# A change to a kernel

A Trainium2 kernel in raw Bass. Each change is traced through the code before it is run; then its result is given, and at the end why.

## The inputs

From the reference program:

~~~python
kernel_name = 'mk_adj_resnorm_d4_adj_64_c667c9'
~~~

The reference program's inputs, by name, type and shape:

~~~text
x: float32 [8, 2048, 64]
adj: float32 [2048, 2048]
L0_gnn_embedding: float32 [2048, 16]
L0_gnn_weight: float32 [16, 3, 64, 64]
L0_gnn_bias: float32 [16, 64]
L1_gnn_a: float32 [128, 1]
L2_gnn_W: float32 [64, 64]
L2_gnn_b: float32 [64]
L3_gnn_intervention_value: float32 [1, 64]
L3_gnn_W1: float32 [64, 128]
L3_gnn_b1: float32 [64]
L3_gnn_W2: float32 [64, 64]
L3_gnn_b2: float32 [64]
~~~

## The kernel

This version passes the check below. Parts that the changes do not touch are left out, as marked.

~~~python
import numpy as np
import concourse.bass as bass
from concourse import mybir
from contextlib import ExitStack
F32 = mybir.dt.float32
F16 = mybir.dt.float16
I32 = mybir.dt.int32
ALU = mybir.AluOpType
ACT = mybir.ActivationFunctionType
AX = mybir.AxisListType
RED = bass.bass_isa.ReduceOp
NT = 16
B, C, D = 8, 64, 16
# ... lines 14 to 17 left out
EDGE = 64.0
LAM = 64.0
DV = 5
(cZ, cW2, cWL, cTot, cQmax, cNQmin, cX, cQmin, cV0, cSV, cKG0, cIV, cC0, cC1, cT0, cT1, cT2, cT3, cCW, cFin,
 cEz, cIQ, cHB, cFirst) = range(24)
cNM, cNG, cRho, cRho64, cIRho = 24, 26, 28, 30, 32
cSG, cISG, cKG = 36, 40, 44
# ... lines 25 to 38 left out
        + [("R", jt) for jt in range(9, 13)]
        + [("E1", 0), ("E1", 1), ("R", 13), ("E1", 2), ("E1", 3), ("R", 14), ("R", 15), ("dg",)]
        + pieces("P1", 0) + [("E1", 4), ("E1", 5), ("wm",), ("E1", 6), ("E1", 7), ("E1", 8)]
        + pieces("P1", 1) + [("nb",), ("wn",), ("E1", 9), ("dx", 0), ("t1", 0), ("dx", 1), ("t1", 1), ("dx", 2)]
        + [("xs", 0), ("xs", 1)]
        + pieces("P1", 2) + [("t1", 2), ("dx", 3), ("t1", 3), ("E1", 10), ("bounds",), ("xs", 2)]
        + pieces("P1", 3)[0:3] + pieces("P2", 0) + [("E2", 0), ("P1", 3, 3), ("E1", 11)])
def middle_order():
    after = {}
    def at(u, t, *steps):
        after.setdefault((u, t), []).extend(steps)
    for c in range(NC):
        for j in range(4):
            at(4 * c + j + 1, 1, ("sq", 0, c, j))
        u = 4 * c + 4
        at(u, 2, ("var", 0, c))
        at(u, 3, ("rs", 0, c), ("apply", 0, c, 0), ("apply", 0, c, 1))
        at(u, 4, ("apply", 0, c, 2), ("apply", 0, c, 3), ("sum", c))
        if c == 3:
            u += 4
        at(u + 1, 1, ("mean", c), ("row_a", c))
        at(u + 1, 3, ("row_b", c))
        for j in range(4):
            at(u + 2, j, ("addrow", c, j))
            at(u + 2, j + 1, ("sq", 1, c, j))
        at(u + 3, 0, ("var", 1, c))
        at(u + 3, 1, ("rs", 1, c), ("apply", 1, c, 0), ("split", c, 0))
        for j in (1, 2, 3):
            at(u + 3, j + 1, ("apply", 1, c, j), ("split", c, j))
# ... lines 68 to 74 stand in the diff
        if u in (1, 2, 5, 6):
            v = {1: 4, 2: 5, 5: 6, 6: 7}[u]
            beside += pieces("P1", v) + [("E1", 8 + v)]
        beside += pieces("P2", u + 1) + [("E2", u + 1)] if u < 15 else pieces("P", 0) + [("E", 0)]
        each = len([x for x in beside if x[0][0] == "P"]) // 4
        for t in range(4):
            n = 0
            while beside and (n < each or beside[0][0][0] == "E"):
                n += beside[0][0][0] == "P"
                order.append(beside.pop(0))
            order += [("Z", u, t), ("add", u, t)]
            order += after.pop((u, t), [])
            if c < 3 and j < 2:
                v = 4 * (c + 1) + 2 * j + t // 2
                order.append(("dx" if t % 2 == 0 else "t1", v))
        order += after.pop((u, 4), [])
    return order, after
def last_order(after):
    order = []
    late = {}
    def at(k, *steps):
        late.setdefault(k, []).extend(steps)
    for (u, t) in sorted(after):
# ... lines 98 to 117 stand in the diff
            for j in range(4):
                at(16 * p + 4 * c + 6 + j, ("G", p + 1, c, j))
    at(4, ("rows",))
    for it in range(NT):
        at(6 + 2 * it, ("chk", it))
    at(39, ("flags",))
    for c in range(NC):
        late[48 + 4 * c].insert(0, ("fin", c))
    for k in range(max(late) + 1):
        if k == 47:
            order.append(("branch",))
        order += late.get(k, [])
        if 0 < k < 64:
            order += pieces("P", k) + [("E", k)]
    return order
MIDDLE, _rest = middle_order()
TAIL = last_order(_rest)
_cut = TAIL.index(("branch",))
BEFORE, AFTER = MIDDLE + TAIL[:_cut], TAIL[_cut + 1:]
def gnn_kernel(nc, x_in, at_in, a_in, embt_in, sm_in, bx_in, w0_in, a12_in, w0bb_in, out):
    ctx = ExitStack()
    with ctx:
        def sb(name, shape, dt):
            return ctx.enter_context(nc.sbuf_tensor(name, shape, dt))
        def sem(name):
            return ctx.enter_context(nc.semaphore(name))
        Bm = sb("Bm", [128, NT, N], F16)
        S = sb("S", [128, 2, NT, BC], F16)
        T = sb("T", [128, NC, 2, N], F16)
        X = sb("X", [128, NT, BC], F32)
# ... lines 148 to 150 left out
        SM = sb("SM", [128, 1041], F32)
        hat = sb("hat", [128, 2, 6, 128], F16)
        dg = sb("dg", [128, NT, 128], F16)
        i16 = sb("i16", [128, 128], F16)
        ones = sb("ones", [128, 128], F32)
# ... lines 156 to 161 left out
        cs = sb("cs", [128, 56], F32)
# ... lines 163 to 169 left out
        rmax, cnt, nr, sg1, q64, q1, cw, r64, tmp16, cw2 = (ra[:, k, :] for k in range(10))
        rows = SM[:, 0:256].rearrange("p (k c) -> p k c", c=C)
        emb = SM[:, 256:512].rearrange("p (t d) -> p t d", d=D)
        BD = SM[:, 512:1024].rearrange("p (k n) -> p k n", n=128)
# ... lines 174 to 180 left out
        s_bm, s_xhi, s_xlo, s_xm, s_cnt, s_xsum, s_xl, s_xc = (
            sem(f"s_{k}") for k in ("bm", "xhi", "xlo", "xm", "cnt", "xsum", "xl", "xc"))
        s_xa = sem("s_xa")
# ... lines 184 to 187 left out
        s_nbm, s_nb, s_b2b, s_wm, s_wmc, s_abs, s_wn, s_wnc, s_hs, s_hh, s_hl = (
# ... lines 189 to 191 left out
        s_fl, s_flr, s_cw, s_tot, s_flag, s_vc = (sem(f"s_{k}") for k in ("fl", "flr", "cw", "tot", "flag", "vc"))
        s_p2, s_u2h, s_u2, s_sc, s_zp, s_za, s_ab, s_add = (
# ... lines 194 to 196 left out
        s_sq, s_red, s_var, s_sd, s_rs = (sem(f"s_{k}") for k in ("sq", "red", "var", "sd", "rs"))
        s_n = [sem(f"s_n{k}") for k in range(4)]
# ... lines 199 to 215 left out
        def col(k):
            return cs[:, k:k + 1]
        def grid(ap, n=C):
            return ap.rearrange("p (b c) -> p b c", c=n)
        def each_b(ap64):
            return ap64.unsqueeze(1).broadcast_to([128, B, C])
# ... lines 222 to 228 left out
        def xpart(c, j):
            return X[:, 4 * j:4 * j + 4, chunk(c)]
# ... lines 231 to 247 left out
        Y = [T3[:, 1024 + 128 * k:1152 + 128 * k] for k in range(3)]
# ... lines 249 to 251 left out
        XS = BD[:, :, :].rearrange("p k n -> p (k n)")
        CR = flatR[:, 4224:4480].rearrange("p (k c) -> p k c", c=C)
        rk = flatR[:, 4480:4544].rearrange("p (k t) -> p k t", t=NT)
        xs = hat[:, 0, 0:2, :].rearrange("p k n -> p (k n)").bitcast(F32).rearrange("p (t b) -> p t b", b=B)
        wsum = ROW[:, 0, 64:128]
        embt = [T3[64 * h:64 * h + D, 0:1024] for h in range(2)]
        nbias = [T3[64 * h:64 * h + D, 1024:1024 + C] for h in range(2)]
# ... lines 259 to 272 left out
        GN = {x[1:]: n for n, x in enumerate(y for y in TAIL if y[0] == "G")}
# ... lines 274 to 289 left out
        def take_banks():
            held = {1: (s_u1, 12), 2: (s_u1, 11), 3: (s_wmc, 1), 4: (s_nb, 1), 5: (s_nb, 2), 6: (s_wnc, 1), 7: (s_wnc, 2)}
            for steps, banks in ((HEAD, (3, 4, 5, 6, 7)), (MIDDLE, (1,)), (TAIL, (3, 4, 5, 6, 7))):
# ... lines 293 to 299 left out
                for step in steps:
# ... lines 301 to 305 left out
                    elif kind in ("W", "D", "F"):
                        done = ({"W": s_y2, "D": s_dl, "F": s_y3}[kind], 4 * step[1] + step[2] + 1)
                    elif kind == "G":
                        done = (s_ut, GN[step[1:]] + 1)
                    else:
                        continue
# ... lines 312 to 325 left out
        SQN, SQPREV, VARN, RSN = {}, {}, {}, {}
        def norm_key(x):
            return (3, *x[1:]) if x[0][-1] == "3" else x[1:]
        def number_norms():
            held = {}
            for x in MIDDLE + TAIL:
                if x[0] == "sq":
# ... lines 333 to 337 left out
                elif x[0] in ("rs", "rs3"):
                    RSN[norm_key(x)] = len(RSN)
# ... lines 340 to 343 left out
        def st_part(L, c, j, k):
            if L == 3:
                return ST[:, 2 + j % 2, k, 0:8]
            return ST[:, (c % 2) + (2 if L == 1 else 0), k, :]
        def sync_head(e):
# ... lines 349 to 351 left out
            def pair(m):
                if m >= 3:
                    e.wait_ge(s_bm, 2 * m - 4)
                h, t = divmod(2 * m, NT)
                e.dma_start(flatR[:, 2048 * (m % 3):2048 * (m % 3) + 2048].rearrange("p (t i) -> p t i", t=2),
                            atr[:, h, t:t + 2, :]).then_inc(s_ring[m % 3], 16)
# ... lines 358 to 362 left out
            pair(1)
            tiles_of_x(3)
            pair(2)
            e.dma_start(w0, w0_in).then_inc(s_w0, 16)
            pair(3)
# ... lines 368 to 370 left out
            pair(4)
            pair(5)
            for h in range(2):
                e.dma_start(T3[64 * h:64 * h + D, 0:1024 + C], embt_in[D * h:D * h + D, :]).then_inc(s_embed, 16)
            tiles_of_x(5)
            for m in range(6, NT):
                pair(m)
# ... lines 378 to 382 left out
        def sync_fast(e):
            for u in range(16):
                c, j = divmod(u, 4)
                e.wait_ge(s_n[3], u + 1)
                e.dma_start(orr[:, c, 4 * j:4 * j + 4, :], xpart(c, j)).then_inc(s_out, 16)
# ... lines 388 to 397 left out
        def by_weight(e, o, c, j, kind):
            for k in range(4):
# ... lines 400 to 402 left out
                e.matmul(ok, th, hat[:, 0, kind, :], start=True, stop=False)
                e.matmul(ok, tl, hat[:, 0, kind, :], start=False, stop=False)
                m = e.matmul(ok, th, hat[:, 1, kind, :], start=False, stop=True)
# ... lines 406 to 444 left out
        def tensor_head(e):
# ... lines 446 to 463 left out
            for step in HEAD:
# ... lines 465 to 478 left out
                elif kind == "wm":
# ... lines 480 to 482 left out
                    e.matmul(bank(3)[:, 0:128], BX[:, 2, :], BD[:, 0, :], start=True, stop=True)
                    e.matmul(bank(3)[:, 128:256], BX[:, 2, :], BD[:, 2, :], start=True, stop=True)
                    e.matmul(bank(3)[:, 256:320], b2b, BD[0:64, 0, 0:64], start=True, stop=False)
                    e.matmul(bank(3)[:, 256:320], b2b, BD[0:64, 2, 0:64], start=False, stop=True).then_inc(s_wm, 1)
                elif kind == "wn":
                    e.wait_ge(s_u1, 7)
                    e.wait_ge(s_abs, 1)
                    e.matmul(bank(6), ones[:, :], ABS, start=True, stop=True).then_inc(s_wn, 1)
                    e.wait_ge(s_u1, 8)
                    e.matmul(bank(7)[:, 0:256], ones[:, :], ABX, start=True, stop=True).then_inc(s_wn, 1)
# ... lines 493 to 496 left out
        def tensor_steps(e, steps):
            for step in steps:
# ... lines 499 to 533 left out
                elif kind == "mean":
                    o = pe_aux(e, step)
                    e.wait_ge(s_sum, step[1] + 1)
                    e.matmul(o, ones[:, :], XS, start=True, stop=True).then_inc(s_mean, 1)
                elif kind == "P":
# ... lines 539 to 549 left out
                    if q < 3:
                        continue
# ... lines 552 to 557 left out
                    else:
                        kd = min(p - 1, 1)
                        e.matmul(o, hat[:, 0, kd, :], T[:, c, 0, block(j)], start=False, stop=False)
                        e.matmul(o, hat[:, 0, kd, :], T[:, c, 1, block(j)], start=False, stop=False)
                        m = e.matmul(o, hat[:, 1, kd, :], T[:, c, 0, block(j)], start=False, stop=True)
                    m.then_inc(s_p, 1)
                elif kind == "W":
# ... lines 565 to 567 left out
                    e.wait_ge(s_hl, 1)
                    by_weight(e, o, c, j, 5).then_inc(s_w, 1)
                elif kind == "D":
# ... lines 571 to 574 left out
                elif kind == "G":
                    p, c, j = step[1:]
                    o = pe_aux(e, step)
                    if p == 1:
                        e.wait_ge(s_hl, 3)
# ... lines 580 to 588 left out
        def scalar_head(e):
# ... lines 590 to 597 left out
            for step in HEAD:
# ... lines 599 to 608 left out
                elif kind == "wn":
                    e.wait_ge(s_hs, 1)
                    fn(hat[:, 0, 4, :], BX[:, 0, :], ACT.Copy, scale=col(cW2))
                    fn(hat[:, 0, 5, :], BX[:, 1, :], ACT.Copy, scale=col(cWL)).then_inc(s_hh, 1)
# ... lines 613 to 618 left out
        def act_e1(e, n):
# ... lines 620 to 624 left out
            elif n in (12, 14):
                e.wait_ge(s_xc, 4 * (n - 10))
            e.activation(T[:, c, 0, block(j)], bank(b), ACT.Copy, scale=1.0 / EDGE).then_inc(s_u1h, 1)
        def act_e2(e, u):
            e.wait_ge(s_p2, u + 1)
            if u >= 3:
                e.wait_ge(s_zp, 8 * (u - 2))
            e.activation(U2[:, u % 3, 0, :], bank(0), ACT.Copy, scale=1.0 / EDGE).then_inc(s_u2h, 1)
        def act_dx(e, u):
            c, j = divmod(u, 4)
            e.wait_ge(s_dxm, u + 1)
            if c >= 2:
                e.wait_ge(s_zp, 32 * (c - 1))
            else:
                e.wait_ge(s_bm, 2 * NT)
            e.activation(DX[:, c % 2, 0, block(j)], bank(aux_bank["dx", u]), ACT.Copy,
                         scale=1.0 / EDGE).then_inc(s_dxh, 1)
        def act_t1(e, u):
            c, j = divmod(u, 4)
            e.wait_ge(s_t1e, u + 1)
            e.wait_ge(s_dxm, u + 1)
            e.activation(spart(0, c, j), four(t1buf(u)), ACT.Copy).then_inc(s_t1h, 1)
        def scalar_steps(e, steps):
            def fn(o, i, f, **kw):
                return e.activation(o, i, f, **kw)
            for step in steps:
                kind = step[0]
                if kind == "E1":
                    act_e1(e, step[1])
                elif kind == "dx":
                    act_dx(e, step[1])
                elif kind == "t1":
# ... lines 657 to 663 stand in the diff
                           scale=cs[:, cRho64 + t:cRho64 + t + 1]).then_inc(s_hh, 1)
                elif kind == "Z":
                    u, t = step[1:]
                    c, j = divmod(u, 4)
                    n4, it = 4 * u + t, 4 * j + t
                    if n4:
                        e.wait_ge(s_ab, n4)
                    for g in range(2):
                        e.wait_ge(s_acc[0], 5 * n4 + (3, 5)[g])
                        e.wait_ge(s_acc[1], 5 * n4 + (2, 5)[g])
                        ps = zpair(2 * n4 + g)
                        for d in range(DV, 8):
                            fn(grid(AT[:, 3 * g + d - DV, :]), ps[:, :, d, :], ACT.Copy,
                               scale=emb[:, it, 8 * g + d:8 * g + d + 1]).then_inc(s_za, 1)
                elif kind == "sq":
                    L, c, j = step[1:]
                    u = 4 * c + j
                    if L == 0:
                        e.wait_ge(s_add, 4 * u + 4)
                    else:
                        e.wait_ge((None, s_y1, s_y2, s_y3)[L], u + 1)
                    if SQPREV[L, c, j] is not None:
                        e.wait_ge(s_red, SQPREV[L, c, j] + 1)
                    fn(four(sq_buf(L, c, j)), xpart(c, j), ACT.Square).then_inc(s_sq, 1)
                elif kind in ("var", "var3"):
                    L, c, j = (*norm_key(step), 0)[:3]
                    e.wait_ge(s_var, VARN[norm_key(step)] + 1)
                    fn(st_part(L, c, j, 1), st_part(L, c, j, 2), ACT.Sqrt).then_inc(s_sd, 1)
                elif kind == "row_a":
                    e.wait_ge(s_neg, step[1] + 1)
                    fn(ROW[:, 1, :], ROW[:, 1, :], ACT.Exp).then_inc(s_exp, 1)
                elif kind == "split":
                    c, j = step[1:]
                    e.wait_ge(s_p2, 4 * c + 4)
                    e.wait_ge(s_n[1], 4 * c + j + 1)
                    fn(spart(0, c, j), xpart(c, j), ACT.Copy).then_inc(s_sh, 1)
                elif kind == "E":
# ... lines 701 to 704 left out
                    if p == 0:
                        fn(T[:, c, 0, block(j)], bank(product_bank(k)), ACT.Copy, scale=1.0 / EDGE).then_inc(s_zh, 1)
                    else:
# ... lines 708 to 710 left out
                        if p == 1:
                            e.wait_ge(s_sc, 1)
                        else:
                            e.wait_ge(s_kg, 4 * (p - 2) + c + 1)
                        fn(RT[kk % 3], bank(product_bank(k)), ACT.Relu,
                           scale=col(cKG0) if p == 1 else col(cKG + c)).then_inc(s_gt, 1)
                elif kind == "v0":
                    c, j = step[1:]
                    e.wait_ge(s_p, 4 * c + 4)
                    e.wait_ge(s_n[2], 4 * c + j + 1)
                    if j == 0:
                        e.wait_ge(s_vt, 2 * c + 2)
                        e.wait_ge(s_sc, 1)
                        fn(stile(0, 0, c), V0T, ACT.Copy, scale=col(cSV))
                        fn(S[:, 0, 1:4, chunk(c)], X[:, 1:4, chunk(c)], ACT.Copy, scale=col(cSV)).then_inc(s_vh, 1)
                    else:
                        fn(spart(0, c, j), xpart(c, j), ACT.Copy, scale=col(cSV)).then_inc(s_vh, 1)
                elif kind == "D":
                    c, j = step[1:]
                    e.wait_ge(s_d, 4 * c + j + 1)
                    fn(T[:, c, 0, block(j)], bank(aux_bank[step]), ACT.Copy, scale=1.0 / EDGE).then_inc(s_dh, 1)
                elif kind == "G":
# ... lines 733 to 748 left out
        def ts(e, o, i, s1, s2, o1, o2=None):
            if o2 is None:
                return e.tensor_scalar(o, i, s1, None, o1)
            return e.tensor_scalar(o, i, s1, s2, o1, o2)
        def stt(e, o, a, s, b, f, g):
            return e.scalar_tensor_tensor(out=o, in0=a, scalar=s, in1=b, op0=f, op1=g)
        def red(e, o, i, f, absolute=False, negate=False):
            return e.tensor_reduce(o, i, op=f, axis=AX.X, apply_absolute_value=absolute, negate=negate)
        def lo_half(e, o, ps, hi, done):
            stt(e, o, ps, 1.0 / EDGE, hi, ALU.mult, ALU.subtract).then_inc(done, 1)
# ... lines 759 to 765 left out
        def dve_t1(e, u):
# ... lines 767 to 770 left out
            e.tensor_tensor(four(t1buf(u)), four(bank(aux_bank["t1", u])),
                            rmax[:, 4 * j:4 * j + 4].unsqueeze(2).broadcast_to([128, 4, 128]),
# ... lines 773 to 783 left out
        def vector_head(e):
# ... lines 785 to 787 left out
            def weights(jt):
                if jt == 6:
                    e.wait_ge(s_small, 16)
                    vc(ts(e, rmax, diag, 1.0 / 512, 1.0, ALU.max, ALU.min))
                    vc(e.reciprocal(q1, rmax))
                    vc(ts(e, q1, q1, 8388608.0, None, ALU.add))
                    vc(ts(e, q1, q1, -8388608.0, None, ALU.add))
                    ts(e, q64, q1, EDGE, None, ALU.mult).then_inc(s_q, 1)
# ... lines 796 to 799 left out
                elif jt == 9:
# ... lines 801 to 803 left out
                    vc(e.tensor_tensor(bx4, bx4, wsum[:, 48:52].unsqueeze(2).broadcast_to([128, 4, C]), ALU.add))
                    vc(red(e, wsum[:, 52:54], rows[:, 0:2, :], ALU.add))
                    vc(ts(e, wsum[:, 52:54], wsum[:, 52:54], -1.0 / C, None, ALU.mult))
                    vc(e.tensor_tensor(bc[:, :, :], rows[:, 0:2, :],
                                       wsum[:, 52:54].unsqueeze(2).broadcast_to([128, 2, C]), ALU.add))
                    vc(ts(e, bc[:, :, :], bc[:, :, :], LAM, None, ALU.mult))
                    ts(e, b2b, ones[0:64, :], b2c, None, ALU.mult).then_inc(s_b2b, 1)
# ... lines 811 to 813 left out
                elif jt == 13:
                    e.wait_ge(s_embed, 32)
                    for h in range(2):
                        p = slice(64 * h, 64 * h + D)
                        vc(red(e, wsum[p, 54:55], nbias[h], ALU.add))
                        vc(ts(e, wsum[p, 54:55], wsum[p, 54:55], -1.0 / C, None, ALU.mult))
                        m = e.tensor_tensor(nbias[h], nbias[h], wsum[p, 54:55].broadcast_to([D, C]), ALU.add)
# ... lines 821 to 823 left out
                    red(e, col(cIV), rows[:, 2, :], ALU.max, True)
                    red(e, col(cC0), rows[:, 3, :], ALU.max, True)
            e.wait_ge(s_const, 5)
            for jt in range(NT):
# ... lines 828 to 831 left out
                ts(e, Bm[:, jt, 0:1024], half[jt % 6], 0.0, EDGE, ALU.not_equal, ALU.mult).then_inc(s_bm, 1)
                e.wait_ge(s_xhi, jt + 1)
                stt(e, S[:, 1, jt, :], X[:, jt, :], SX, S[:, 0, jt, :], ALU.mult, ALU.subtract).then_inc(s_xlo, 1)
                weights(jt)
            for step in HEAD:
                kind = step[0]
                if kind == "R":
                    n = NT + step[1]
                    e.wait_ge(s_ring[n // 2 % 3], 16 * (n // 6 + 1))
                    ts(e, Bm[:, step[1], 1024:2048], half[n % 6], 0.0, EDGE, ALU.not_equal, ALU.mult).then_inc(s_bm, 1)
                elif kind == "wz":
# ... lines 843 to 845 left out
                    e.reciprocal(col(cZ), col(cZ)).then_inc(s_wz, 1)
                elif kind == "wlo":
                    e.wait_ge(s_whi, 1)
                    stt(e, WZ[:, 1, :, :].rearrange("p k n -> p (k n)"), w0, col(cZ),
                        WZ[:, 0, :, :].rearrange("p k n -> p (k n)"), ALU.mult, ALU.subtract).then_inc(s_wlo, 1)
# ... lines 851 to 858 left out
                elif kind == "wm":
                    e.wait_ge(s_wm, 1)
                    vc(e.tensor_tensor(c1row[:, :], bank(3)[:, 256:320], rows[:, 3, :], ALU.add))
                    e.tensor_copy(BD[:, 1::2, :], bank(3)[:, 0:256].rearrange("p (k n) -> p k n", n=128)).then_inc(s_wmc, 1)
                    red(e, col(cC1), c1row[:, :], ALU.max, True)
                    bx2 = BX[:, 0:2, :].rearrange("p k n -> p (k n)")
                    stt(e, ABX, bx2, -1.0, bx2, ALU.mult, ALU.max)
                    e.wait_ge(s_wmc, 1)
                    bd4 = BD[:, :, :].rearrange("p k n -> p (k n)")
                    stt(e, ABS, bd4, -1.0, bd4, ALU.mult, ALU.max).then_inc(s_abs, 1)
                elif kind == "wn":
                    e.wait_ge(s_wn, 1)
                    red(e, cs[:, cNM:cNM + 4], bank(6).rearrange("p (k n) -> p k n", n=128), ALU.max).then_inc(s_wnc, 1)
                    e.wait_ge(s_wn, 2)
                    red(e, cs[:, cW2:cW2 + 2], bank(7)[:, 0:256].rearrange("p (k n) -> p k n", n=128),
                        ALU.max).then_inc(s_wnc, 1)
                    e.wait_ge(s_wnc, 2)
                    vc(ts(e, cs[:, cW2:cW2 + 2], cs[:, cW2:cW2 + 2], 1e-30, 1.0 / 16384, ALU.max, ALU.mult))
                    vc(ts(e, col(cFin), col(cW2), LAM, None, ALU.mult))
                    e.reciprocal(cs[:, cW2:cW2 + 2], cs[:, cW2:cW2 + 2]).then_inc(s_hs, 1)
                    e.wait_ge(s_hh, 1)
                    stt(e, hat[:, 1, 4, :], BX[:, 0, :], col(cW2), hat[:, 0, 4, :], ALU.mult, ALU.subtract)
                    stt(e, hat[:, 1, 5, :], BX[:, 1, :], col(cWL), hat[:, 0, 5, :], ALU.mult, ALU.subtract).then_inc(s_hl, 1)
                elif kind == "dx":
                    dve_dx(e, step[1])
                elif kind == "t1":
                    dve_t1(e, step[1])
                elif kind == "E2":
                    dve_e2(e, step[1])
                elif kind == "bounds":
                    vc(e.tensor_tensor(tmp16, q1, rmax, ALU.mult))
                    vc(ts(e, tmp16, tmp16, -1.0, None, ALU.add))
                    red(e, fl[:, 0:1], tmp16, ALU.max, True)
                    red(e, fl[:, 1:2], q1, ALU.max)
                    red(e, fl[:, 2:3], q1, ALU.min, negate=True)
                    e.wait_ge(s_xm, NT)
                    red(e, fl[:, 3:4], xm[:, :], ALU.max).then_inc(s_fl, 1)
                    vc(e.tensor_tensor(emb[:, :, :], emb[:, :, :], rmax.unsqueeze(2).broadcast_to([128, NT, D]), ALU.mult))
                    vc(ts(e, emb[:, :, :], emb[:, :, :], col(cEz), None, ALU.mult))
# ... lines 898 to 903 stand in the diff
                    dve_e1(e, step[1])
                elif kind == "xs":
                    dve_xs(e, step[1])
                elif kind == "dx":
                    dve_dx(e, step[1])
                elif kind == "t1":
                    dve_t1(e, step[1])
                elif kind == "E2":
                    u = step[1]
# ... lines 913 to 918 stand in the diff
                    fc(ts(e, pair(cRho64), pair(cNG), 1e-30, None, ALU.max))
                    fc(e.reciprocal(pair(cRho64), pair(cRho64)))
                    fc(ts(e, pair(cRho64), pair(cRho64), col(cQmin), 1.5, ALU.mult, ALU.mult))
                    fc(ts(e, pair(cRho), pair(cNM), 1e-30, 1.0 / 400, ALU.max, ALU.mult))
                    fc(e.reciprocal(pair(cRho), pair(cRho)))
# ... lines 924 to 956 stand in the diff
                    n4, it = 4 * u + t, 4 * j + t
                    xv, yv = grid(X[:, it, chunk(c)]), grid(Y[n4 % 3])
                    if c == 0:
                        e.wait_ge(s_xc, it + 1)
                    for g in range(2):
                        e.wait_ge(s_zp, 2 * n4 + g + 1)
                        ps = zpair(2 * n4 + g)
                        for d in range(DV):
                            k, i = (5 * g + d) % 2, (5 * g + d) // 2
                            w = emb[:, it, 8 * g + d:8 * g + d + 1]
                            if i:
                                e.wait_ge(s_acc[k], 5 * n4 + i)
                            if k == 1 and i == 0:
                                if n4 >= 3:
                                    e.wait_ge(s_add, n4 - 2)
                                m = ts(e, yv, ps[:, :, d, :], w, None, ALU.mult)
                            else:
                                v = (xv, yv)[k]
                                m = stt(e, v, ps[:, :, d, :], w, v, ALU.mult, ALU.add)
                            m.then_inc(s_acc[k], 1)
                elif kind == "sq":
                    L, c, j = step[1:]
                    o = st_part(L, c, j, 0)
                    e.wait_ge(s_sq, SQN[L, c, j] + 1)
                    red(e, o if L == 3 else o[:, 8 * j:8 * j + 8], grid(sq_buf(L, c, j)), ALU.add).then_inc(s_red, 1)
                elif kind == "var":
                    L, c = step[1:]
                    e.wait_ge(s_red, SQN[L, c, 3] + 1)
                    if L < 2 and c >= 2:
                        e.wait_ge(s_n[L], 4 * (c - 1))
                    elif L == 2:
                        e.wait_ge(*((s_n[0], 12 + 4 * c) if c < 2 else (s_n[2], 4 * (c - 1))))
                    a, b = ((1 / 64 / 4096, 1e-5 / 4096), (1 / 64 / 4096, 1e-5), (1 / 64 / 4096, 1e-5))[L]
                    ts(e, st_part(L, c, 0, 2), st_part(L, c, 0, 0), a, b, ALU.mult, ALU.add).then_inc(s_var, 1)
                elif kind == "var3":
                    c, j = step[1:]
                    u = 4 * c + j
                    e.wait_ge(s_red, SQN[3, c, j] + 1)
                    e.wait_ge(*((s_n[1], 16) if u < 2 else (s_n[3], u - 1)))
                    ts(e, st_part(3, c, j, 2), st_part(3, c, j, 0), 1 / 64, 1e-5 * 4096, ALU.mult, ALU.add).then_inc(s_var, 1)
                elif kind in ("rs", "rs3"):
                    L, c, j = (*norm_key(step), 0)[:3]
                    e.wait_ge(s_sd, VARN[norm_key(step)] + 1)
                    s0, s1, s2 = (st_part(L, c, j, k) for k in range(3))
                    fc(e.reciprocal(s1, s1))
                    fc(e.tensor_tensor(s0, s1, s1, ALU.mult))
# ... lines 1003 to 1009 stand in the diff
                    r = st_part(L, c, j, 2)[:, 8 * j:8 * j + 8].rearrange("p (t b) -> p t b", b=2)
                    e.tensor_tensor(v, v, r.unsqueeze(3).broadcast_to([128, 4, 2, C]), ALU.mult).then_inc(s_n[L], 1)
                elif kind == "row_a":
                    c = step[1]
                    e.wait_ge(s_mean, c + 1)
                    if c:
                        e.wait_ge(s_y1, 4 * c)
                    red(e, ROW[:, 0, :], bank(aux_bank["mean", c]).rearrange("p (t d) -> p d t", d=128),
                        ALU.add).then_inc(s_msum, 1)
                    e.wait_ge(s_msum, c + 1)
                    ts(e, ROW[:, 1, :], ROW[:, 0, :], 1 / LAM / N, 0.0, ALU.mult, ALU.min).then_inc(s_neg, 1)
                    fc(ts(e, ROW[:, 0, :], ROW[:, 0, :], 1 / LAM / N, 0.0, ALU.mult, ALU.max))
                elif kind == "row_b":
                    c = step[1]
                    row = grid(ROW[:, 0, :])
                    e.wait_ge(s_exp, c + 1)
                    fc(stt(e, ROW[:, 0, :], ROW[:, 1, :], -1.0, ROW[:, 0, :], ALU.add, ALU.add))
                    fc(red(e, wst[:, :], row, ALU.add))
                    fc(ts(e, wst[:, :], wst[:, :], -1.0 / C, None, ALU.mult))
                    fc(e.tensor_tensor(row, row, wst[:, :].unsqueeze(2).broadcast_to([128, 2, C]), ALU.add))
                    ts(e, ROW[:, 0, :], ROW[:, 0, :], LAM, None, ALU.mult).then_inc(s_row, 1)
                elif kind == "E":
                    k = step[1]
                    p, u = divmod(k, 16)
                    c, j = divmod(u, 4)
                    hi = T[:, c, 0, block(j)]
                    if p == 0:
                        e.wait_ge(s_zh, k + 1)
# ... lines 1038 to 1045 left out
                elif kind == "W":
# ... lines 1047 to 1050 left out
                    e.wait_ge(s_sc, 1)
                    for i in range(4):
                        t = 4 * j + i
                        v = X[:, t, chunk(c)]
                        m = stt(e, v, ps[:, 128 * i:128 * i + 128], cw[:, t:t + 1], v, ALU.mult, ALU.add)
                    m.then_inc(s_y2, 1)
                elif kind == "v0":
                    c, j = step[1:]
                    e.wait_ge(s_vh, 4 * c + j + 1)
                    if j == 0:
                        stt(e, stile(1, 0, c), V0T, col(cSV), stile(0, 0, c), ALU.mult, ALU.subtract)
                        stt(e, S[:, 1, 1:4, chunk(c)], X[:, 1:4, chunk(c)], col(cSV), S[:, 0, 1:4, chunk(c)],
                            ALU.mult, ALU.subtract).then_inc(s_vl, 1)
                    else:
                        stt(e, spart(1, c, j), xpart(c, j), col(cSV), spart(0, c, j), ALU.mult, ALU.subtract).then_inc(s_vl, 1)
                elif kind == "D":
# ... lines 1067 to 1069 left out
                elif kind == "G":
# ... lines 1071 to 1075 left out
                    for i in range(4):
                        t = 4 * j + i
                        m = stt(e, grid(UT[n % 3][:, 128 * i:128 * i + 128]),
                                grid(bank(aux_bank[step])[:, 128 * i:128 * i + 128]), r64[:, t:t + 1],
                                CR[:, c:c + 1, :].broadcast_to([128, 2, C]), ALU.mult, ALU.add)
# ... lines 1081 to 1085 left out
                elif kind == "step":
                    p, c = step[1:]
                    sG, iG = cs[:, cSG + c:cSG + c + 1], cs[:, cISG + c:cISG + c + 1]
                    e.wait_ge(s_gmr, 4 * (p - 1) + c + 1)
                    fc(e.tensor_tensor(col(cT0), gmr[:, c, 1:2], iG, ALU.mult))
                    fc(e.tensor_tensor(col(cT1), col(cT0), col(cIQ), ALU.mult))
                    fc(ts(e, col(cT1), col(cT1), col(cNG + 1), col(cC1), ALU.mult, ALU.add))
                    fc(ts(e, col(cT1), col(cT1), fr[:, 1:2], None, ALU.mult))
                    fc(stt(e, col(cT0), col(cT0), col(cNM + 1), col(cT1), ALU.mult, ALU.add))
                    fc(ts(e, col(cT0), col(cT0), 1e-10, 1.0 / 30000, ALU.max, ALU.mult))
                    fc(ts(e, CR[:, c, :], c1row[:, :], sG, col(cRho + 1), ALU.mult, ALU.mult))
                    fc(e.reciprocal(sG, col(cT0)))
                    fc(ts(e, cs[:, cKG + c:cKG + c + 1], sG, iG, col(cIRho + 1), ALU.mult, ALU.mult))
                    e.tensor_copy(iG, col(cT0)).then_inc(s_kg, 1)
                    e.wait_ge(s_kg, 4 * (p - 1) + c + 1)
                elif kind == "rows":
                    fc(ts(e, CR[:, :, :], rows[:, 3:4, :].broadcast_to([128, NC, C]), col(cRho), col(cFirst), ALU.mult, ALU.mult))
                elif kind == "fin":
                    c = step[1]
                    fc(ts(e, rk[:, c, :], rmax, cs[:, cISG + c:cISG + c + 1], col(cFin), ALU.mult, ALU.mult))
                elif kind == "F":
# ... lines 1107 to 1110 left out
                    for i in range(4):
                        t = 4 * j + i
                        v = X[:, t, chunk(c)]
                        m = stt(e, v, ps[:, 128 * i:128 * i + 128], rk[:, c, t:t + 1], v, ALU.mult, ALU.add)
                    m.then_inc(s_y3, 1)
                elif kind == "out":
                    c, j = step[1:]
                    e.wait_ge(s_rs, RSN[3, c, j] + 1)
                    v = xpart(c, j).rearrange("p t (b o) -> p t b o", o=C)
                    r = st_part(3, c, j, 2).rearrange("p (t b) -> p t b", b=2).unsqueeze(3).broadcast_to([128, 4, 2, C])
                    e.tensor_tensor(v, v, r, ALU.mult).then_inc(s_n[3], 1)
# ... lines 1122 to 1125 left out
                elif kind == "flags":
# ... lines 1127 to 1129 left out
                    fc(stt(e, cw2, cnt, 1.0 / EDGE, sg1, ALU.mult, ALU.subtract))
                    red(e, sums[:, 0, 0:1], cw2, ALU.add)
                    fc(e.tensor_tensor(sg1, sg1, q1, ALU.not_equal))
                    fc(e.tensor_tensor(nr, nr, rmax, ALU.add))
# ... lines 1134 to 1137 left out
                    f = lambda k: cs[:, cF + k:cF + k + 1]
# ... lines 1139 to 1142 left out
                    ts(e, cs[:, cF - 2:cF], sums[:, 1, :], 0.0, None, ALU.not_equal)
# ... lines 1144 to 1149 left out
                    red(e, fi[:, :], cs[:, cF - 2:cF + 6], ALU.max).then_inc(s_flag, 1)
        def pool_t1(e, u):
            c, j = divmod(u, 4)
            e.wait_ge(s_t1h, u + 1)
            e.tensor_tensor(spart(1, c, j), four(t1buf(u)), spart(0, c, j), ALU.subtract).then_inc(s_t1, 1)
        def pool_xs(e, g):
# ... lines 1156 to 1158 left out
            for jt in (2 * g, 2 * g + 1):
                xt = grid(X[:, jt, :])
                e.tensor_tensor(xt, xt, xs[:, jt, :].unsqueeze(2).broadcast_to([128, B, C]), ALU.add).then_inc(s_xa, 1)
                e.wait_ge(s_xa, jt + 1)
                e.tensor_tensor(xt, xt, each_b(grid(NB[jt // 8])[:, jt % 8, :]), ALU.add).then_inc(s_xc, 1)
        def gpsimd_head(e):
            ident = ROW[:, 0, :]
            e.memset(ident, 0.0).then_inc(s_const, 1)
            e.memset(ones[:, :], 1.0).then_inc(s_const, 1)
# ... lines 1168 to 1174 left out
            e.tensor_tensor(w0[:, 0:1024], w0[:, 0:1024], w0[:, 2048:3072], ALU.subtract).then_inc(s_wa, 1)
# ... lines 1176 to 1179 left out
            e.tensor_tensor(w48, w48, wsum[:, 0:48].unsqueeze(2).broadcast_to([128, 48, C]), ALU.add).then_inc(s_wb, 1)
# ... lines 1181 to 1190 left out
        def gpsimd_steps(e, steps, pc):
            def add(o, a, b, f=ALU.add):
                return e.tensor_tensor(o, a, b, f)
            for step in steps:
# ... lines 1195 to 1210 left out
                    e.wait_ge(s_ab, n4 + 1)
                    pc(add(AC[:, 0:128], AC[:, 0:128], AC[:, 128:256]))
                    pc(add(AC[:, 0:128], AC[:, 0:128], AC[:, 256:384]))
                    e.wait_ge(s_acc[0], 5 * n4 + 5)
                    pc(add(v, v, AC[:, 0:128]))
                    e.wait_ge(s_acc[1], 5 * n4 + 5)
                    add(v, v, Y[n4 % 3]).then_inc(s_add, 1)
                    e.wait_ge(s_add, n4 + 1)
                elif kind == "sum":
                    c = step[1]
                    e.wait_ge(s_n[0], 4 * c + 2)
                    if c:
                        e.wait_ge(s_mean, c)
                    else:
                        e.wait_ge(s_hl, 3)
                    pc(add(four(XS), xpart(c, 0), xpart(c, 1)))
                    e.wait_ge(s_n[0], 4 * c + 3)
                    pc(add(four(XS), four(XS), xpart(c, 2)))
                    e.wait_ge(s_n[0], 4 * c + 4)
                    add(four(XS), four(XS), xpart(c, 3)).then_inc(s_sum, 1)
                elif kind == "addrow":
                    c, j = step[1:]
                    e.wait_ge(s_row, c + 1)
                    e.wait_ge(s_n[0], 4 * c + j + 1)
                    add(xpart(c, j), xpart(c, j), ROW[:, 0:1, :].broadcast_to([128, 4, 128])).then_inc(s_y1, 1)
                elif kind == "split":
                    c, j = step[1:]
                    xv = xpart(c, j).rearrange("p t (b o) -> p t b o", o=C)
                    e.wait_ge(s_sh, 4 * c + j + 1)
# ... lines 1240 to 1251 stand in the diff
                    if c:
                        e.wait_ge(s_vl, 4 * c - 3)
                    e.tensor_copy(V0T, X[:, 0, chunk(c)]).then_inc(s_vt, 1)
                    e.wait_ge(s_vt, 2 * c + 1)
                    ts(e, grid(V0T[0:1, :]), rows[0:1, 2:3, :].broadcast_to([1, 2, C]), LAM, None, ALU.mult).then_inc(s_vt, 1)
                elif kind == "D":
                    c, j = step[1:]
                    xv = xpart(c, j).rearrange("p t (b o) -> p t b o", o=C)
                    e.wait_ge(s_vl, 4 * c + j + 1)
                    add(xv, xv, bc[:, 1:2, :].unsqueeze(1).broadcast_to([128, 4, 2, C])).then_inc(s_b2, 1)
                elif kind == "G":
                    p, c, j = step[1:]
                    n = GN[p, c, j]
                    e.wait_ge(s_uh, n + 1)
                    add(spart(1, c, j), four(UT[n % 3]), spart(0, c, j), ALU.subtract).then_inc(s_ul, 1)
                elif kind == "E" and step[1] >= 16:
                    k = step[1]
                    p, u = divmod(k, 16)
                    c, j = divmod(u, 4)
                    kk = k - 16
                    e.wait_ge(s_gh, kk + 1)
                    add(T[:, c, 1, block(j)], RT[kk % 3], T[:, c, 0, block(j)], ALU.subtract).then_inc(s_gl, 1)
                elif kind == "gmax":
                    p, c = step[1:]
                    e.wait_ge(s_gmx, 4 * (p - 1) + c + 1)
                    e.partition_all_reduce(gmr[:, c, 1:2], gmr[:, c, 0:1], 128, RED.max).then_inc(s_gmr, 1)
        BIG = Bm[:, :, :].rearrange("p t n -> p (t n)").bitcast(F32)
        V = S[:, :, :, :].rearrange("p h t n -> p (h t n)").bitcast(F32).rearrange("p (t n) -> p t n", t=NT)
# ... lines 1280 to 1342 left out
        def tensor_slow(e):
# ... lines 1344 to 1383 left out
            for b in range(B):
                for it in range(NT):
                    after_vector()
                    f32mm(PS[:, it * 128:(it + 1) * 128], ones[:, :], hP[:, 0:128], True, True).then_inc(q_pe, 1)
# ... lines 1388 to 1436 left out
        def vector_slow(e):
# ... lines 1438 to 1460 left out
            def norm(it):
                xt = grid(X[:, it, :])
                s0, s1, s2 = (ST[:, 0, k, 0:8] for k in range(3))
                wide = lambda s: s.unsqueeze(2).broadcast_to([128, B, C])
# ... lines 1465 to 1471 left out
                vc(e.reciprocal(s1, s1))
# ... lines 1473 to 1483 left out
            for it in range(NT):
                vc(stt(e, E[:, it, :], E[:, it, :], 2.0, X[:, it, :], ALU.mult, ALU.subtract))
            for it in range(NT):
# ... lines 1487 to 1489 left out
                for d in range(D):
                    vc(stt(e, xt, each_b(bb[:, d, :]), emb[:, it, d:d + 1], xt, ALU.mult, ALU.add))
                for b in range(B):
                    ask(q_dv, "pe")
                    v = X[:, it, C * b:C * b + C]
                    for d in range(D):
                        vc(stt(e, v, PS[:, 2048 + C * d:2048 + C * d + C], emb[:, it, d:d + 1], v, ALU.mult, ALU.add))
# ... lines 1497 to 1502 left out
            for b in range(B):
# ... lines 1504 to 1507 left out
                for it in range(NT):
                    fetch(1)
                    vc(ts(e, hU, hrow, s12[:, 0, it, b:b + 1], None, ALU.add))
                    vc(stt(e, hU, hU, 0.2, hU, ALU.mult, ALU.max))
                    vc(ts(e, hM, row_a, 0.5, None, ALU.is_gt))
                    vc(e.tensor_tensor(hU, hU, hM, ALU.mult))
                    vc(ts(e, hM, hM, 1.0, 9000000000000000.0, ALU.subtract, ALU.mult))
# ... lines 1515 to 1520 left out
                    vc(e.reciprocal(small8[:, 2:3], small8[:, 1:2]))
# ... lines 1522 to 1524 left out
                    vc(stt(e, E[:, it, C * b:C * b + C], small8[:, 128:192], -1.0, small8[:, 64:128], ALU.add, ALU.add))
# ... lines 1526 to 1540 left out
            vc(e.reciprocal(tmp16, tmp16))
            for it in range(NT):
                vc(e.tensor_tensor(tmp, E[:, it, :], V[:, it, :], ALU.add))
                vc(stt(e, X[:, it, :], tmp, tmp16[:, it:it + 1], X[:, it, :], ALU.mult, ALU.add))
# ... lines 1545 to 1547 left out
            vc(e.tensor_copy(grid(V[0:1, 0, :]), rows[0:1, 2:3, :].broadcast_to([1, B, C])))
# ... lines 1549 to 1648 left out
        args.append(nc.dram_tensor(name, a.shape, mybir.dt.from_np(a.dtype), kind="ExternalInput").ap())
# ... lines 1650 to 1654 left out
~~~

## The check

Each version is built for the chip and then run in the instruction-level simulator with its race detector on. The run must end, and the outputs must be finite and agree with the reference within bounds. A version can fail by a data race, a semaphore race, a deadlock, NaN or inf, wrong values, a read of memory that it has not written, or a refusal by the build. The simulator fills memory that was never written with NaN and refuses most reads of bytes that still belong to an earlier tile.

## Change 1, to the kernel above

~~~diff
--- before.py
+++ after.py
@@ -68,7 +68,8 @@
     order = []
     for k in range(5):
         at(k // 2, 1 + 2 * (k % 2), ("xs", 3 + k))
-    at(2, 4, ("scales",))
+    for k in range(3):
+        at(1, k, ("scales", k))
     for u in range(16):
         c, j = divmod(u, 4)
         beside = []
@@ -98,20 +99,20 @@
         at(u - 16, *after[u, t])
     for c in range(NC):
         for j in range(4):
-            at(4 * c + j + 2, ("W", c, j))
-            at(4 * c + j + 3, ("sq", 2, c, j))
+            at(4 * c + j + 3, ("W", c, j))
+            at(4 * c + j + 4, ("sq", 2, c, j))
             at(48 + 4 * c + j + 2, ("F", c, j))
             at(48 + 4 * c + j + 3, ("sq", 3, c, j), ("var3", c, j))
             at(48 + 4 * c + j + 4, ("rs3", c, j), ("out", c, j))
-        k = 4 * c + 6
+        k = 4 * c + 7
         at(k, ("var", 2, c))
         at(k + 1, ("rs", 2, c), ("apply", 2, c, 0), ("apply", 2, c, 1))
         at(k + 2, ("apply", 2, c, 2), ("apply", 2, c, 3), ("v0", c, 0), ("v0", c, 1))
         at(k + 3, ("v0", c, 2), ("v0", c, 3))
-        at(k + 5, ("D", c, 0), ("D", c, 1))
-        at(k + 6, ("D", c, 2), ("D", c, 3))
-        at(k + 7, ("G", 1, c, 0), ("G", 1, c, 1))
-        at(k + 8, ("G", 1, c, 2), ("G", 1, c, 3))
+        at(k + 4, ("D", c, 0), ("D", c, 1))
+        at(k + 5, ("D", c, 2), ("D", c, 3))
+        at(k + 6, ("G", 1, c, 0), ("G", 1, c, 1))
+        at(k + 7, ("G", 1, c, 2), ("G", 1, c, 3))
         for p in (1, 2):
             at(16 * p + 4 * c + 5, ("gmax", p, c))
             at(16 * p + 4 * c + 6, ("step", p, c))
@@ -657,7 +658,7 @@
                     act_t1(e, step[1])
                 elif kind == "E2":
                     act_e2(e, step[1])
-                elif kind == "scales":
+                elif kind == "scales" and step[1] == 0:
                     e.wait_ge(s_hs, 2)
                     for t in range(2):
                         fn(hat[:, 0, t:4:2, :], BD[:, t::2, :], ACT.Copy,
@@ -898,6 +899,35 @@
         def vector_steps(e, steps, fc):
             def pair(k):
                 return cs[:, k:k + 2]
+            def scales_b(qmax):
+                e.wait_ge(s_hs, 2)
+                fc(e.reciprocal(pair(cIRho), pair(cRho64)))
+                fc(ts(e, col(cV0), col(cIV), 8.0, None, ALU.max))
+                fc(e.tensor_tensor(col(cT0), col(cV0), col(cC0), ALU.max))
+                fc(ts(e, col(cT0), col(cT0), qmax, 1.0 / 30000, ALU.mult, ALU.mult))
+                fc(e.reciprocal(col(cT1), col(cT0)))
+                fc(ts(e, col(cSV), col(cT1), 1.0 / LAM, None, ALU.mult))
+                fc(e.tensor_tensor(col(cHB), cs[:, cNG:cNG + 1], cs[:, cNM:cNM + 1], ALU.add))
+                fc(stt(e, col(cHB), col(cHB), col(cV0), col(cC0), ALU.mult, ALU.add))
+                fc(e.tensor_tensor(col(cHB), col(cHB), col(cC1), ALU.max))
+                fc(ts(e, col(cHB), col(cHB), 1e-10, qmax, ALU.max, ALU.mult))
+                fc(ts(e, col(cHB), col(cHB), 1.0 / 30000, None, ALU.mult))
+                fc(e.reciprocal(col(cT2), col(cHB)))
+                fc(ts(e, col(cKG0), col(cT2), col(cIRho), col(cT0), ALU.mult, ALU.mult))
+                fc(ts(e, cs[:, cSG:cSG + 4], ones[:, 0:4], col(cT2), None, ALU.mult))
+                fc(ts(e, cs[:, cISG:cISG + 4], ones[:, 0:4], col(cHB), None, ALU.mult))
+                fc(e.tensor_copy(col(cFirst), col(cT1)))
+            def scales_c():
+                fc(ts(e, r64, rmax, 1.0 / EDGE, None, ALU.mult))
+                fc(e.tensor_tensor(cw, q1, rmax, ALU.mult))
+                fc(ts(e, cw, cw, 1.0, col(cWL), ALU.add, ALU.mult))
+                fc(e.reciprocal(cw, cw))
+                e.tensor_tensor(cw, cw, rmax, ALU.mult).then_inc(s_sc, 1)
+                e.wait_ge(s_sc, 1)
+                for t in range(2):
+                    e.wait_ge(s_hh, 2 + t)
+                    stt(e, hat[:, 1, t:4:2, :], BD[:, t::2, :], cs[:, cRho64 + t:cRho64 + t + 1], hat[:, 0, t:4:2, :],
+                        ALU.mult, ALU.subtract).then_inc(s_hl, 1)
             for step in steps:
                 kind = step[0]
                 if kind == "E1":
@@ -913,6 +943,12 @@
                     dve_e2(e, u)
                 elif kind == "scales":
                     qmax = fr[:, 1:2]
+                    if step[1] == 1:
+                        scales_b(qmax)
+                        continue
+                    elif step[1] == 2:
+                        scales_c()
+                        continue
                     e.wait_ge(s_flr, 1)
                     fc(ts(e, col(cQmin), fr[:, 2:3], -1.0, None, ALU.mult))
                     fc(e.reciprocal(col(cIQ), col(cQmin)))
@@ -924,33 +960,6 @@
                     fc(ts(e, pair(cRho), pair(cRho), 1.0, None, ALU.min))
                     fc(e.tensor_tensor(pair(cRho), pair(cRho), pair(cRho64), ALU.min))
                     ts(e, pair(cRho64), pair(cRho), EDGE, None, ALU.mult).then_inc(s_hs, 1)
-                    e.wait_ge(s_hs, 2)
-                    fc(e.reciprocal(pair(cIRho), pair(cRho64)))
-                    fc(ts(e, col(cV0), col(cIV), 8.0, None, ALU.max))
-                    fc(e.tensor_tensor(col(cT0), col(cV0), col(cC0), ALU.max))
-                    fc(ts(e, col(cT0), col(cT0), qmax, 1.0 / 30000, ALU.mult, ALU.mult))
-                    fc(e.reciprocal(col(cT1), col(cT0)))
-                    fc(ts(e, col(cSV), col(cT1), 1.0 / LAM, None, ALU.mult))
-                    fc(e.tensor_tensor(col(cHB), cs[:, cNG:cNG + 1], cs[:, cNM:cNM + 1], ALU.add))
-                    fc(stt(e, col(cHB), col(cHB), col(cV0), col(cC0), ALU.mult, ALU.add))
-                    fc(e.tensor_tensor(col(cHB), col(cHB), col(cC1), ALU.max))
-                    fc(ts(e, col(cHB), col(cHB), 1e-10, qmax, ALU.max, ALU.mult))
-                    fc(ts(e, col(cHB), col(cHB), 1.0 / 30000, None, ALU.mult))
-                    fc(e.reciprocal(col(cT2), col(cHB)))
-                    fc(ts(e, col(cKG0), col(cT2), col(cIRho), col(cT0), ALU.mult, ALU.mult))
-                    fc(ts(e, cs[:, cSG:cSG + 4], ones[:, 0:4], col(cT2), None, ALU.mult))
-                    fc(ts(e, cs[:, cISG:cISG + 4], ones[:, 0:4], col(cHB), None, ALU.mult))
-                    fc(e.tensor_copy(col(cFirst), col(cT1)))
-                    fc(ts(e, r64, rmax, 1.0 / EDGE, None, ALU.mult))
-                    fc(e.tensor_tensor(cw, q1, rmax, ALU.mult))
-                    fc(ts(e, cw, cw, 1.0, col(cWL), ALU.add, ALU.mult))
-                    fc(e.reciprocal(cw, cw))
-                    e.tensor_tensor(cw, cw, rmax, ALU.mult).then_inc(s_sc, 1)
-                    e.wait_ge(s_sc, 1)
-                    for t in range(2):
-                        e.wait_ge(s_hh, 2 + t)
-                        stt(e, hat[:, 1, t:4:2, :], BD[:, t::2, :], cs[:, cRho64 + t:cRho64 + t + 1], hat[:, 0, t:4:2, :],
-                            ALU.mult, ALU.subtract).then_inc(s_hl, 1)
                 elif kind == "Z":
                     u, t = step[1:]
                     c, j = divmod(u, 4)
@@ -1003,7 +1012,7 @@
                     fc(e.tensor_tensor(s0, s0, s2, ALU.mult))
                     fc(ts(e, s0, s0, -0.5, 1.5, ALU.mult, ALU.add))
                     e.tensor_tensor(s2, s1, s0, ALU.mult).then_inc(s_rs, 1)
-                elif kind == "apply" and step[1] < 2:
+                elif kind == "apply":
                     L, c, j = step[1:]
                     e.wait_ge(s_rs, RSN[L, c] + 1)
                     v = xpart(c, j).rearrange("p t (b o) -> p t b o", o=C)
@@ -1240,12 +1249,6 @@
                     add(spart(1, c, j), xpart(c, j), spart(0, c, j), ALU.subtract).then_inc(s_sl, 1)
                     e.wait_ge(s_sl, 4 * c + j + 1)
                     add(xv, xv, bc[:, 0:1, :].unsqueeze(1).broadcast_to([128, 4, 2, C])).then_inc(s_bl, 1)
-                elif kind == "apply" and step[1] == 2:
-                    c, j = step[2:]
-                    e.wait_ge(s_rs, RSN[2, c] + 1)
-                    xv = xpart(c, j).rearrange("p t (b o) -> p t b o", o=C)
-                    r = st_part(2, c, j, 2)[:, 8 * j:8 * j + 8].rearrange("p (t b) -> p t b", b=2)
-                    add(xv, xv, r.unsqueeze(3).broadcast_to([128, 4, 2, C]), ALU.mult).then_inc(s_n[2], 1)
                 elif kind == "v0" and step[2] == 0:
                     c = step[1]
                     e.wait_ge(s_n[2], 4 * c + 1)
~~~

### Trace

1. Hunks in order.
- H1: `("scales",)` at (2,4) becomes `("scales", k)` at (1,0), (1,1), (1,2) of MIDDLE.
- H2: W and `sq 2` move one slot later; the `var 2` base becomes k=4c+7; D moves to k+4 and k+5, G1 to k+6 and k+7. In absolute slots W, sq, var, rs, apply and v0 move by +1; D (4c+11, 4c+12) and G1 (4c+13, 4c+14) stay. It touches the aux bank rotation, SQN/VARN/RSN, s_vl, s_n[2].
- H3: ScalarE runs scales only for part 0 (s_hs, s_hh, hat, BD).
- H4 to H6: the VectorE scales block is split into part 0, `scales_b` and `scales_c` (cs, cw, r64, hat, s_hs, s_hh, s_hl, s_sc).
- H7, H8: `apply` for L=2 moves from GpSimd to VectorE (X, ST, s_rs, s_n[2]).

2. Can the earlier scales deadlock on s_flr? The order at u=1 is Z(1,0), add, scales 0, Z(1,1), add, xs 5, sq, scales 1, Z(1,2), scales 2, Z(1,3). Part 0 waits `s_flr >= 1`. Its source is `s_fl` in "bounds", which is in HEAD. The line that increments s_flr is left out, as is its engine position. If it follows `s_fl` in a head function, it precedes all of MIDDLE. ScalarE waits `s_hs >= 2` (1 from "wn", 2 from part 0), then does Z(1,1). VectorE reaches part 0 after Z(1,0), which needs nothing from ScalarE beyond that point. `scales_c` waits `s_hh >= 2, 3`, both raised by ScalarE at (1,0). No cycle appears in the printed lines.

3. Inputs of the earlier scales. cNM, cNG, cW2, cWL come from "wn"; cIV, cC0 from weights(13); cC1 and c1row from "wm"; q1, rmax from weights(6). All are `vector_head` work on VectorE. BD is read by ScalarE and VectorE; its alias XS is overwritten by GpSimd "sum" 0 at (4,4) after `wait_ge(s_hl, 3)`. s_hl counts 1 at "wn", then 2 and 3 in `scales_c`, and each of those follows the s_hh wait for ScalarE's read. The overwrite stays ordered.

4. Are the hat slots free earlier? Scales writes `hat[:, 0, 0:4]` and `hat[:, 1, 0:4]`. The alias `xs = hat[:, 0, 0:2, :]` is 256 F16, viewed as 128 F32, shaped [16 tiles, 8]. So `xs[:, jt, :]` takes F32 elements 8jt to 8jt+7. Tiles 0 to 7 lie in `hat[:,0,0]`, tiles 8 to 15 in `hat[:,0,1]`. ScalarE's scales writes t=0: slots 0, 2, then t=1: slots 1, 3. Both halves of xs are overwritten.

5. When is xs used? `at(k // 2, 1 + 2 * (k % 2), ("xs", 3 + k))` gives xs 3 at (0,1), xs 4 at (0,3), xs 5 at (1,1), xs 6 at (1,3), xs 7 at (2,1). `pool_xs(g)` reads `xs[:, jt, :]` for jt = 2g, 2g+1 on GpSimd, so g runs to tile 15. The old position (2,4) came after xs 7 at (2,1). There ScalarE had passed Z(2,2) and Z(2,3), whose `wait_ge(s_ab, n4)` ties it to GpSimd's add steps, which stand after `pool_xs(7)`, and that function's `wait_ge(s_xa, jt + 1)` completes each xs read. The old position was therefore ordered behind every xs use. The new position (1,0) precedes xs 5, 6 and 7.

6. Which access pair is unordered? ScalarE at (1,0) writes slot 1 (tiles 8 to 15) after `s_hs >= 2` and then raises `s_hh`.
- Tiles 8, 9 (xs 4 at (0,3)): ScalarE's Z(1,0) has n4=4 and waits `s_ab >= 4`, from add(0,3). The order at (0,3) is Z, add, then xs 4. So `s_ab >= 4` is raised before `pool_xs(4)` begins on GpSimd. VectorE's Z(1,0) waits `s_xc >= it+1 = 5` and `s_add >= 2`; neither covers tile 8. s_flr lies in the head. No printed wait orders GpSimd's read of `xs[:, 8:10]` against ScalarE's write of `hat[:,0,1]`. The body of act_e2, act_dx and act_e1 for E1 12 waits `s_xc >= 8`, covering tiles 0 to 7 only. That leaves a write-after-read pair open on tiles 8, 9.
- Tiles 10, 11 (xs 5 at (1,1)): VectorE runs `dve_xs(5)` after Z(1,1) and before `scales_b`. The first `s_hh` wait on VectorE is in `scales_c` at (1,2). The body of `dve_xs` is left out; it predates the change, where s_hh 2 and 3 were raised after it, so a wait for those values there would have deadlocked the passing version. GpSimd's `pool_xs(5)` follows add(1,1), whose s_za-side dependence on ScalarE's Z(1,1) puts it after the scales issue.
- Tiles 12 to 15 (xs 6, 7): these come after `scales_c`. If `dve_xs` writes xs there, it overwrites `hat[:,0,1]`, later read by `matmul(o, hat[:, 0, kd, :], ...)` with kd=1. If xs was written earlier, GpSimd reads F16 weights as F32. Either way the values are wrong.
The race on slot 1 occurs first, at (1,0), well before any output.

7. `apply` for L=2 on VectorE. It waits `s_rs >= RSN[2,c]+1`, incremented by VectorE's own rs step placed just before in slot k+1, so the same-engine read of s2 has its wait. X was written by W (s_y2), read by ScalarE sq, reduced via s_sq, then var and rs: all chained. Operands are SBUF F32 in the same form as L<2. s_n[2] is now raised in order c, j by one engine. Consumers ScalarE v0 (`s_n[2] >= 4c+j+1`) and GpSimd v0 follow in slots k+2, k+3. The removed GpSimd block carried only the s_rs wait. `var 2` for c=2 at slot 15 waits `s_n[2] >= 4`, raised at slot 9. This part holds.

8. Shifted tail. c=0: W at 3 to 6, sq at 4 to 7, var 7, v0 at 9, 10, D at 11, 12, G1 at 13, 14. c=3: v0 at 21, 22, D at 23, 24, G1 at 25, 26. D still follows the v0 steps it needs through `s_vl >= 4c+j+1`. GpSimd v0 for c=1 at slot 13 waits `s_vl >= 1`, raised at slot 9. Counters and banks are derived from TAIL; the bank rotation lines are left out. No fault shows here.

9. Ranking. The aliasing of `xs` with `hat[:,0,0:2]` is broken by moving scales ahead of xs 5 to 7. Corrupt values would follow on every schedule, but the unordered ScalarE write against GpSimd's read of tiles 8, 9 comes first in the run. The forecast is a data race in SBUF on `hat`.

Verdict before the run: it fails with a data race (chance of passing: 6 in 100).

### Result

The version failed with a data race.

~~~text
RaceCondition: Single-core race (core 0)
WRITE(hat) without proper synchronization with prior op READ(hat) which is Pool instruction #61, but this WRITE is only synchronized with Pool instructions through #56.
Prior Instruction I-37053 :  PL TensorTensor wait:S[s_xm]>=16 out=[dt.float32@X_set+4096:[[8192, 128], [1, 512]]] in=[dt.float32@X_set+4096:[[8192, 128], [1, 512]], dt.float32@hat_set+64:[[768, 128], [1, 8], [0, 64]]] op=AluOpType.add  update:S[s_xa]++1
Current Instruction I-34680 : ACT Activation out=[dt.float16@hat_set+128:[[1536, 128], [256, 2], [1, 128]]] in=[dt.float32@SM_set+640:[[1041, 128], [256, 2], [1, 128]], 0, dt.float32@cs_set+31:[[56, 128], [1, 1]], 0] func=ActivationFunctionType.Copy  update:S[s_hh]++1
~~~

## Trying a fix

Steps 4 to 6 found this: `hat_set+64` is xs tile 8, read by Pool #61; ScalarE's write at +128 F16 is slots 1 and 3, ordered only through Pool #56. Part 0 must return behind `xs` 7 at (2,1) and Z(2,3), staying split across slots.

~~~diff
--- before.py
+++ after.py
@@ -70,5 +70,5 @@
         at(k // 2, 1 + 2 * (k % 2), ("xs", 3 + k))
     for k in range(3):
-        at(1, k, ("scales", k))
+        at(2 + (k + 3) // 4, (k + 3) % 4, ("scales", k))
     for u in range(16):
         c, j = divmod(u, 4)
~~~

The parts land at (2,3), (3,0) and (3,1). ScalarE then writes `hat` after Z(2,3) waits `s_ab >= 11`, which likely comes from Pool's add(2,2), behind xs 7. No ScalarE or VectorE step stands between (2,3) and the old (2,4), so part 0 keeps its passing place. `s_hl` 3 still precedes `sum` 0 at (4,4). The risk left is a fault hidden in the shifted tail, where bank lines are left out. Chance of passing: 86 in 100.

The patched version passed the check.

The run bears out the placement: part 0 after Z(2,3) ends the race, and the later parts run clean, though the patched version was not run on a chip. The patch cures the fault. It gives up the early start, not the split into three slots; a ScalarE wait for `s_xa` 16 at (2,3) would state the same order openly. That `s_ab` 11 is raised in add(2,2) is a guess at left-out lines. The shifted tail was not tested alone.

## Why change 1 failed

The rule comes from the code and the message: `hat[:, 0, 0, :]` may be rewritten only after tiles 0 to 7 of `xs` have been read, and `hat[:, 0, 1, :]` only after tiles 8 to 15. Before the change, the undivided `scales` step at (2,4) followed Z(2,3), whose `s_ab >= 11` likely comes from add(2,2), which stands after xs 7 on GpSimd.

The race could do harm on a chip too: the Trainium skill, "Trainium Architecture — The Big Picture", says engines synchronize only through semaphores, and none orders this write after that read.

The trace in hindsight. Step 6, first bullet, decided it; steps 4 and 5 supply the aliasing and the place of the last xs step.

False: step 2, "xs 5, sq": the order at (1,1) is sq, xs 5, scales 1. Step 5, "Z(2,2) and Z(2,3)": Z(2,2) waits `s_ab >= 10`, likely from add(2,1), before xs 7; Z(2,3), with 11, covers it. Step 6, "act_e2, act_dx and act_e1 … waits `s_xc >= 8`": that wait is in `act_e1` alone, and E1 12 likely comes after the write. Step 6, "The first `s_hh` wait on VectorE is in `scales_c`": the "wn" step of `vector_head` already waits `s_hh >= 1`; `scales_c` holds the first wait for the values 2 and 3.

Steps 2, 3, 5, 6 and 8 rested on left-out lines (`s_flr`, the step of `weights` that fills `cIV` and `cC0`, `s_ab`, `dve_xs`, bank rotation). The second fault, xs 5 to 7 after scales, is absent from the patched version, whose run also clears steps 7 and 8 in the simulator.

To carry over. When a step is moved earlier in a hand-written schedule, list every view that aliases the buffer it writes, find the last read or write under the other name that must come before the step, and, where another engine makes that access, check that the writer's path waits for a semaphore value that is reached only once that access has completed.
